# A change to a kernel

A Trainium2 kernel in Tile. Each change is traced through the code before it is run; then its result is given, and at the end why.

## The inputs

From the reference program:

~~~python
kernel_name = 'mk_conv_seq_d2_conv_nchw256_46142e'
def setup_inputs(seed: int = 0):
    np.random.seed(seed)
    _w = jnp.asarray
    def _rec_inputs():
        import jax
        import jax.numpy as jnp
        _gk = jax.random.key(seed)
        x = 7.22e-05 + 1 * jax.random.normal(jax.random.fold_in(_gk, 1), (8, 256, 64, 64), jnp.float32)
        return x
    x = _rec_inputs()
    def _L0_conv_setup():
        import jax, jax.numpy as jnp
        import numpy as np
        B, C, H, W = (8, 256, 64, 64)
        HEADS = 8
        R = 4
        EPS = 1e-06
        key = jax.random.key(seed)
        ks = jax.random.split(key, 6)
        s = lambda k, shape: jax.random.normal(k, shape, jnp.float32) * 0.02
        return {'x': jax.random.normal(ks[0], (B, C, H, W), jnp.float32), 'w_q': s(ks[1], (C, C)), 'w_kv': s(ks[2], (2 * C, C)), 'w_sr': s(ks[3], (C, C, R, R)), 'norm_g': jnp.ones((C,), jnp.float32), 'norm_b': jnp.zeros((C,), jnp.float32), 'w_out': s(ks[4], (C, C)), 'gamma_s': jnp.ones((1,), jnp.float32)}
    _L0_conv_all = _L0_conv_setup()
    _L0_conv_in = {k: v for k, v in _L0_conv_all.items() if k in ('w_q', 'w_kv', 'w_sr', 'norm_g', 'norm_b', 'w_out', 'gamma_s', )}
    del _L0_conv_all
    def _L1_conv_setup():
        import jax, jax.numpy as jnp
        import numpy as np
        DIM = 8
        ATT_EPS = 1e-15
        BN_EPS = 1e-06
        def _relu_linear_att(ms, H, W):
            B = ms.shape[0]
            d = DIM
            qkv = ms.reshape(B, -1, 3 * d, H * W).transpose(0, 1, 3, 2)
            q = jax.nn.relu(qkv[..., :d])
            k = jax.nn.relu(qkv[..., d:2 * d])
            v = qkv[..., 2 * d:]
            v = jnp.pad(v, ((0, 0), (0, 0), (0, 0), (0, 1)), constant_values=1.0)
            kv = jnp.einsum('bhnd,bhne->bhde', k, v)
            out = jnp.einsum('bhnd,bhde->bhne', q, kv)
            out = out[..., :-1] / (out[..., -1:] + ATT_EPS)
            return out.transpose(0, 1, 3, 2).reshape(B, -1, H, W)
        key = jax.random.key(seed)
        ks = jax.random.split(key, 6)
        B, C, H, W = (8, 256, 64, 64)
        td = 256
        return {'x': jax.random.normal(ks[0], (B, C, H, W), jnp.float32), 'w_qkv': jax.random.normal(ks[1], (3 * td, C), jnp.float32) * 0.05, 'w_dw': jax.random.normal(ks[2], (3 * td, 1, 5, 5), jnp.float32) * 0.05, 'w_pw': jax.random.normal(ks[3], (96, 8, 8), jnp.float32) * 0.05, 'w_proj': jax.random.normal(ks[4], (C, 2 * td), jnp.float32) * 0.05, 'bn_gamma': jnp.ones((C,), jnp.float32), 'bn_beta': jnp.zeros((C,), jnp.float32), 'bn_mean': jnp.zeros((C,), jnp.float32), 'bn_var': jnp.ones((C,), jnp.float32)}
    _L1_conv_all = _L1_conv_setup()
    _L1_conv_in = {k: v for k, v in _L1_conv_all.items() if k in ('w_qkv', 'w_dw', 'w_pw', 'w_proj', 'bn_gamma', 'bn_beta', 'bn_mean', 'bn_var', )}
    del _L1_conv_all
    return {
        "x": x,
        "L0_conv_w_q": _L0_conv_in["w_q"],
        "L0_conv_w_kv": _L0_conv_in["w_kv"],
        "L0_conv_w_sr": _L0_conv_in["w_sr"],
        "L0_conv_norm_g": _L0_conv_in["norm_g"],
        "L0_conv_norm_b": _L0_conv_in["norm_b"],
        "L0_conv_w_out": _L0_conv_in["w_out"],
        "L0_conv_gamma_s": _L0_conv_in["gamma_s"],
        "L1_conv_w_qkv": _L1_conv_in["w_qkv"],
        "L1_conv_w_dw": _L1_conv_in["w_dw"],
        "L1_conv_w_pw": _L1_conv_in["w_pw"],
        "L1_conv_w_proj": _L1_conv_in["w_proj"],
        "L1_conv_bn_gamma": _L1_conv_in["bn_gamma"],
        "L1_conv_bn_beta": _L1_conv_in["bn_beta"],
        "L1_conv_bn_mean": _L1_conv_in["bn_mean"],
        "L1_conv_bn_var": _L1_conv_in["bn_var"],
    }
~~~

## The kernel

This version passes the check below. Parts that the changes do not touch are left out, as marked.

~~~python
from contextlib import ExitStack
from types import SimpleNamespace
import concourse.bass as bass
import concourse.tile as tile
from concourse import mybir
from concourse._compat import with_exitstack
from concourse.masks import make_identity
F32 = mybir.dt.float32
AF = mybir.ActivationFunctionType
ALU = mybir.AluOpType
AX = mybir.AxisListType
P = 128
C = 256
HH = WW = 64
HW = HH * WW
R = 4
NB = HH // R
NK = NB * NB
HEADS = 8
D0 = C // HEADS
D1 = 8
NH = P // D1
KS = 5
QB = 512
NG = HW // QB
LN_EPS = 1e-6
BN_EPS = 1e-6
ATT_EPS = 1e-15
E_BUFS = 12
SUM_MAX = 1e17
INVERSE_MAX = 1e25
PW = WW + KS - 1
RS = 16
NS = HH // RS
BR = QB // WW
PE_TAPS = 6
@with_exitstack
def general(
    ctx: ExitStack,
    tc: tile.TileContext,
    x: bass.AP,
    w_sr: bass.AP,
# ... lines 43 to 53 left out
):
    nc = tc.nc
    B = x.shape[0]
    const = ctx.enter_context(tc.tile_pool(name="g_const", bufs=1))
    xpool = ctx.enter_context(tc.tile_pool(name="g_xpool", bufs=2))
    one = ctx.enter_context(tc.tile_pool(name="g_one", bufs=1))
    two = ctx.enter_context(tc.tile_pool(name="g_two", bufs=2))
    psum = ctx.enter_context(tc.tile_pool(name="g_psum", bufs=1, space=bass.MemoryType.PSUM))
    def bank(name):
        return psum.tile([P, 512], F32, tag="mm", name=name, bufs=4)
    def load_x(b):
        xt = xpool.tile([P, 2, HW], F32, tag="x", name=f"x_g")
        src = x[b].rearrange("(c p) n -> p c n", p=P)
        for i in range(4):
            n = HW // 4
            nc.sync.dma_start(xt[:, :, i * n : (i + 1) * n], src[:, :, i * n : (i + 1) * n])
        return xt
    def load(src, name):
        t = const.tile(list(src.shape), F32, tag=name, name=name)
        nc.sync.dma_start(t, src)
        return t
    wsr = const.tile([P, 2, R * R, C], F32, tag="wsr", name="wsr")
# ... lines 76 to 87 left out
    ident = const.tile([P, P], F32, tag="ident", name="ident")
    make_identity(nc, ident)
    mean_w = const.tile([P, P], F32, tag="mean_w", name="mean_w")
    nc.vector.memset(mean_w, 1.0 / C)
    mhalf = const.tile([P, 2], F32, tag="mhalf", name="mhalf")
    nc.vector.memset(mhalf, -0.5)
    wbd = const.tile([P, 6, P], F32, tag="wbd", name="wbd")
# ... lines 95 to 101 left out
    taps = list(range(KS * KS))
    dve_taps, pe_taps = taps[: len(taps) - PE_TAPS], taps[len(taps) - PE_TAPS :]
    wtap = const.tile([P, 2, PE_TAPS, P], F32, tag="wtap", name="wtap")
    for t in range(2):
        for i, tap in enumerate(pe_taps):
            nc.vector.tensor_scalar_mul(wtap[:, t, i], wbd[:, t], wdw[:, t, tap : tap + 1])
    bn = const.tile([P, 3, 2], F32, tag="bn", name="bn")
# ... lines 109 to 113 left out
    nc.vector.tensor_sub(shift, vec[:, 3], shift)
    def steps(todo):
        for _ in todo:
            pass
    def keys_values(b, xt, kk, vv):
        taps_x = xt.rearrange("p c (i r j s) -> p c i r j s", r=R, s=R, j=WW // R)
        xr = two.tile([P, 2, NK], F32, tag="e", name=f"xr_g", bufs=4)
        for oc in range(2):
            ps = bank(f"sr_g_{oc}")[:, :NK]
            n = 0
            for ci in range(2):
                for tap in range(R * R):
# ... lines 126 to 133 left out
                    if n % 8 == 0:
                        yield
            nc.scalar.copy(xr[:, oc], ps)
        mean = bank(f"mean_g")[:, :NK]
        for ci in range(2):
# ... lines 139 to 142 left out
        sq = two.tile([P, 2, NK], F32, tag="e", name=f"sq_g", bufs=4)
# ... lines 144 to 156 left out
        rstd = two.tile([P, 2, 2], F32, tag="rstd", name=f"rstd_g")
        nc.vector.tensor_scalar_add(rstd[:, 0], var[:, 0:2], LN_EPS)
        nc.gpsimd.tensor_tensor(rstd[:, 1], rstd[:, 0], mhalf, ALU.pow)
        wide = two.tile([P, 2, P], F32, tag="e", name=f"wide_g", bufs=4)
        nc.scalar.copy(wide, rstd[:, 1].unsqueeze(2).to_broadcast([P, 2, P]))
        yield
        rs = bank(f"rs_g")[:, :NK]
        for kc in range(2):
            nc.tensor.matmul(rs[:, kc * P : (kc + 1) * P], wide[:, kc], ident, start=True, stop=True)
        yield
        for ci in range(2):
# ... lines 168 to 172 left out
        for oc in range(2):
            ps = bank(f"k_g_{oc}")[:, :NK]
            for ci in range(2):
                nc.tensor.matmul(
                    ps, wkv[:, ci, oc * P : (oc + 1) * P], xr[:, ci], start=(ci == 0), stop=(ci == 1)
                )
            nc.scalar.copy(kk[:, oc], ps)
        yield
        for kc in range(2):
            ps = bank(f"v_g_{kc}")[:, :C]
            for ci in range(2):
                nc.tensor.matmul(
                    ps, xr[:, ci, kc * P : (kc + 1) * P], wkv[:, ci, C:], start=(ci == 0), stop=(ci == 1)
                )
            nc.scalar.copy(vv[:, kc], ps)
        yield
    def layer0(b, xt):
        kk = one.tile([P, 2, NK], F32, tag="kk", name=f"kk_g")
        vv = one.tile([P, 2, C], F32, tag="vv", name=f"vv_g")
        yield from keys_values(b, xt, kk, vv)
        def queries(g, c):
            ps = bank(f"q_g_{g}_{c}")
            for ci in range(2):
                nc.tensor.matmul(
                    ps,
                    wq[:, ci, c * P : (c + 1) * P],
                    xt[:, ci, g * QB : (g + 1) * QB],
                    start=(ci == 0),
                    stop=(ci == 1),
                )
            qs = two.tile([P, QB], F32, tag="q", name=f"q_g_{g}_{c}")
            nc.scalar.mul(qs, ps, D0**-0.5)
            return qs
        def scores(w):
            g, c, h, bp = w["at"]
            rows = slice(h * D0, (h + 1) * D0)
            u = f"g_{g}_{c}_{h}_{bp}"
            sc = psum.tile([P, 2, NK], F32, tag="sc", name=f"sc_{u}", bufs=2)
            for j in range(2):
                blk = 2 * bp + j
                nc.tensor.matmul(
                    sc[:, j], w["q"][rows, blk * P : (blk + 1) * P], kk[rows, c], start=True, stop=True
                )
            nmax = two.tile([P, 2], F32, tag="nmax", name=f"nmax_{u}")
            nc.vector.tensor_reduce(nmax, sc, AX.X, ALU.max, negate=True)
            w["e"] = two.tile([P, 2, NK], F32, tag="e", name=f"e_{u}", bufs=4)
            for j in range(2):
                nc.scalar.activation(
# ... lines 221 to 223 left out
                    bias=nmax[:, j : j + 1],
                    accum_out=w["sums"][:, 2 * bp + j, h : h + 1],
                )
        def turned(w):
            u = "_".join(map(str, w["at"]))
            pt = bank(f"et_g_{u}").rearrange("p (k j n) -> p k j n", k=2, j=2)
            for kc in range(2):
                for j in range(2):
                    nc.tensor.transpose(pt[:, kc, j], w["e"][:, j, kc * P : (kc + 1) * P], ident)
            w["et"] = two.tile([P, 2, 2, P], F32, tag="et", name=f"et_g_{u}", bufs=3)
            nc.scalar.copy(w["et"], pt)
        def valued(w):
            g, c, h, bp = w["at"]
            if h == bp == 0:
                w["group"]["av"] = psum.tile([P, 4, 4, D0], F32, tag="av", name=f"av_g_{g}_{c}")
# ... lines 239 to 248 left out
        def normed(w):
            u = f"g_{w['at'][0]}_{w['at'][1]}"
            rsum = two.tile([P, 4, 4], F32, tag="rsum", name=f"rsum_{u}")
            nc.vector.reciprocal(rsum, w["sums"])
            tok = two.tile([P, 4, 4, D0], F32, tag="tok", name=f"tok_{u}", bufs=3)
            nc.vector.tensor_tensor(
                tok, w["group"]["av"], rsum.unsqueeze(3).to_broadcast([P, 4, 4, D0]), ALU.mult
            )
            return tok
        def rows_again(g, c, tok):
            pt = bank(f"a_g_{g}_{c}")
            for blk in range(4):
                nc.tensor.transpose(
                    pt[:, blk * P : (blk + 1) * P], tok[:, blk].rearrange("p h d -> p (h d)"), ident
                )
            a = two.tile([P, QB], F32, tag="att", name=f"att_g_{g}_{c}")
            nc.scalar.copy(a, pt)
            return a
        def added(g, att):
            cols = slice(g * QB, (g + 1) * QB)
            for oc in range(2):
                ps = bank(f"o_g_{g}_{oc}")
                for c in range(2):
                    nc.tensor.matmul(
                        ps, wout[:, c, oc * P : (oc + 1) * P], att[c], start=(c == 0), stop=(c == 1)
                    )
                nc.vector.scalar_tensor_tensor(
                    xt[:, oc, cols], ps, gam[:, 0:1], xt[:, oc, cols], ALU.mult, ALU.add
                )
        order = [(g, c, h, bp) for g in range(HW // QB) for c in range(2) for h in range(4) for bp in range(2)]
        per = 8
        work, q, att, toks = {}, {0: queries(0, 0)}, {}, {}
        for n in range(len(order) + 6):
            if n < len(order):
                g, c, h, bp = order[n]
                if n % per == 0:
                    u = f"g_{g}_{c}"
                    sums = two.tile([P, 4, 4], F32, tag="sums", name=f"sums_{u}")
# ... lines 287 to 305 left out
    def qkv_strip(b, xt, chunk, s, made):
        u = f"g_{chunk}_{s}"
        st = two.tile([P, RS + 4, PW], F32, tag="strip", name=f"strip_{u}", bufs=4)
# ... lines 309 to 315 left out
        lo, hi = max(s * RS - 2, 0), min((s + 1) * RS + 2, HH)
        n_pieces = -(-(hi - lo) // BR)
        cuts = [lo + (hi - lo) * i // n_pieces for i in range(n_pieces + 1)]
        for r0, r1 in zip(cuts, cuts[1:]):
# ... lines 320 to 332 left out
            yield
    def tap_view(st, tap, row, rows):
        dy, dx = tap // KS, tap % KS
        return st[:, row + dy : row + dy + rows, dx : dx + WW]
    def depthwise(st, dw, chunk, which):
        for i, tap in enumerate(which):
            src, w = tap_view(st, tap, 0, RS), wdw[:, chunk, tap : tap + 1]
            if i == 0:
                nc.vector.tensor_scalar_mul(dw, src, w)
            else:
                nc.vector.scalar_tensor_tensor(dw, src, w, dw, ALU.mult, ALU.add)
            yield
    def inside(name, st, func):
        flat = two.tile([P, RS * WW], F32, tag="flat", name=name)
        nc.scalar.activation(
            flat.rearrange("p (r w) -> p r w", w=WW), st[:, 2 : RS + 2, 2 : PW - 2], func
        )
        return flat
    def kv_sums(b, t, s, strips, dws, sums, kvm):
        if s == 0:
            sums[t] = psum.tile([P, 2, C], F32, tag="kv", name=f"kv_g_{t}")
        kv = sums[t]
# ... lines 355 to 357 left out
        for i in range(n_tiles):
# ... lines 359 to 369 left out
            kt = two.tile([P, 2, P], F32, tag="kt", name=f"kt_{u}")
            nc.scalar.activation(kt, pt[:, :, 0], AF.Relu)
            vt = two.tile([P, 2, P + 1], F32, tag="vt", name=f"vt_{u}")
# ... lines 373 to 384 left out
        if s == NS - 1:
            for src in range(2):
                m = one.tile([P, P + NH], F32, tag=f"kvm{t}{src}", name=f"kvm_g_{t}_{src}")
# ... lines 388 to 391 left out
    def apply(b, s, xt, strips, dws, kvm):
# ... lines 393 to 410 left out
        for k in range(RS // BR):
            u = f"g_{s}_{k}"
            att = one.tile([P, 4, QB], F32, tag="att1", name=f"att1_{u}")
            tok = None
            for i in range(QB // P + 1):
                last, tok = tok, None
                if i < QB // P:
                    tok = two.tile([P, 2, 2, P], F32, tag="tok", name=f"tok1_{u}_{i}", bufs=3)
                    den = two.tile([P, 2, 2, 2, NH], F32, tag="den", name=f"den_{u}_{i}")
# ... lines 420 to 445 left out
            for oc in range(2):
# ... lines 447 to 451 left out
                y = two.tile([P, QB], F32, tag="y", name=f"y_{u}_{oc}")
# ... lines 453 to 458 left out
    def layer1(b, xt):
        jobs = [(2 * part + t, s, taps) for t in range(2) for s in range(NS) for part in (1, 2)]
        jobs += [(t, s, dve_taps) for s in range(NS) for t in range(2)]
        sums, kvm = {}, {}
        use, pace, ready, pair = iter(()), 1.0, [], []
        steps(qkv_strip(b, xt, *jobs[0][:2], ready))
        for n, (chunk, s, which) in enumerate(jobs):
            st = ready.pop()
            dw = two.tile([P, RS, WW], F32, tag="dw", name=f"dw_g_{chunk}_{s}", bufs=4)
# ... lines 468 to 489 left out
        for _ in use:
# ... lines 491 to 496 left out
def phase(dy, dx):
    return dy // 2 * 8 + dx // 2 * 4 + dy % 2 * 2 + dx % 2
@with_exitstack
def first_pass(ctx: ExitStack, tc: tile.TileContext, a, fine, planes, x2d, kvd, wtd):
    nc = tc.nc
    B = a.x.shape[0]
    const = ctx.enter_context(tc.tile_pool(name="const", bufs=1))
    xpool = ctx.enter_context(tc.tile_pool(name="xpool", bufs=2))
    two = ctx.enter_context(tc.tile_pool(name="two", bufs=2))
    psum = ctx.enter_context(tc.tile_pool(name="psum", bufs=1, space=bass.MemoryType.PSUM))
    def bank(name):
        return psum.tile([P, 512], F32, tag="mm", name=name, bufs=5)
    def load(src, name):
        t = const.tile(list(src.shape), F32, tag=name, name=name)
        nc.sync.dma_start(t, src)
        return t
    x_tiles = {}
    def load_x(b):
        x_tiles[b] = xpool.tile([P, 2, HW], F32, tag="x", name=f"x_{b}")
        src = a.xp[b].rearrange("(c p) n -> p c n", p=P)
        for s in range(NG):
            cols = slice(s * QB, (s + 1) * QB)
            nc.sync.dma_start(x_tiles[b][:, :, cols], src[:, :, cols])
# ... lines 520 to 528 left out
    ident = const.tile([P, P], F32, tag="ident", name="ident")
    make_identity(nc, ident)
    mean_w = const.tile([P, P], F32, tag="mean_w", name="mean_w")
    nc.vector.memset(mean_w, 1.0 / C)
    ones_w = const.tile([P, D0], F32, tag="ones_w", name="ones_w")
    nc.vector.memset(ones_w, 1.0)
    mhalf = const.tile([P, 2], F32, tag="mhalf", name="mhalf")
    nc.vector.memset(mhalf, -0.5)
    seen = const.tile([P, 4 * B * NG], F32, tag="seen", name="seen")
    vt = const.tile([P, 4, 2, 4, D0 + 1], F32, tag="vt", name="vt")
    nc.gpsimd.memset(vt[:, :, :, :, D0:], 1.0)
    kva = const.tile([P, 2, D0 + 1], F32, tag="kva", name="kva")
    def conv_weights():
        for j in (2, 4, 3, 5, 0, 1):
            n = 6 if j >= 2 else 4
            wd = two.tile([P, 16, 6, 16], F32, tag="wd", name=f"wd_{j}", bufs=1)
# ... lines 545 to 547 left out
            for i in range(8):
                w = two.tile([P, 2, 6 * 16, D1], F32, tag="wb", name=f"wb_{j}_{i}", bufs=1)
# ... lines 550 to 559 left out
    def keys_values(b):
        xt = x_tiles[b]
        ln = lambda name: two.tile([P, 2, NK], F32, tag="ln", name=f"{name}_{b}", bufs=3)
        xr = ln("xr")
        ps = psum.tile([P, QB], F32, tag="sr", name=f"sr_{b}").rearrange("p (o k) -> p o k", o=2)
        taps = sorted((phase(dy, dx), dy * R + dx) for dy in range(R) for dx in range(R))
        for f, tap in taps:
            w = two.tile([P, 2, C], F32, tag="wsr", name=f"wsr_{b}_{f}", bufs=4)
# ... lines 568 to 599 left out
        rstd = two.tile([P, 2, 2], F32, tag="rstd", name=f"rstd_{b}")
# ... lines 601 to 614 left out
        kk = two.tile([P, 2, NK], F32, tag="kk", name=f"kk_{b}")
        vv = two.tile([P, 2, C], F32, tag="vv", name=f"vv_{b}")
        kks[b], vvs[b] = kk, vv
        for oc in range(2):
            ps = bank(f"k_{b}_{oc}")[:, :NK]
            for ci in range(2):
                nc.tensor.matmul(
                    ps, wkv[:, ci, oc * P : (oc + 1) * P], xr[:, ci], start=(ci == 0), stop=(ci == 1)
                )
            nc.scalar.copy(kk[:, oc], ps)
        yield
        for kc in range(2):
            ps = bank(f"v_{b}_{kc}")[:, :C]
            for ci in range(2):
                nc.tensor.matmul(
                    ps, xr[:, ci, kc * P : (kc + 1) * P], wkv[:, ci, C:], start=(ci == 0), stop=(ci == 1)
                )
            nc.scalar.copy(vv[:, kc], ps)
        yield
    def queries(b, s, c):
        ps = bank(f"q_{b}_{s}_{c}")
        for ci in range(2):
            nc.tensor.matmul(
                ps,
                wq[:, ci, c * P : (c + 1) * P],
                x_tiles[b][:, ci, s * QB : (s + 1) * QB],
                start=(ci == 0),
                stop=(ci == 1),
            )
        qs = two.tile([P, QB], F32, tag="q", name=f"q_{b}_{s}_{c}")
        nc.scalar.copy(qs, ps)
        return qs
    def scores(b, s, c, kc, qs):
        scs = [bank(f"sc_{b}_{s}_{c}_{kc}_{h}") for h in range(4)]
        for h in range(4):
            rows = slice(h * D0, (h + 1) * D0)
            nc.tensor.matmul(
                scs[h], kks[b][rows, c, kc * P : (kc + 1) * P], qs[rows], start=True, stop=True
            )
        es = []
        for h in range(4):
            e = two.tile([P, QB], F32, tag="e", name=f"e_{b}_{s}_{c}_{kc}_{h}", bufs=E_BUFS)
            nc.scalar.activation(e, scs[h], AF.Exp, scale=D0**-0.5)
            es.append(e)
        return es
    sums, flats, stages = {}, {}, {}
    def valued(b, s, c, kc, es):
        if kc == 0:
            sums["av"] = psum.tile([P, QB], F32, tag="av", name=f"av_{b}_{s}_{c}")
        for h in range(4):
            cols = slice(h * D0, (h + 1) * D0)
            nc.tensor.matmul(
                sums["av"][cols],
                vvs[b][:, kc, c * P + h * D0 : c * P + (h + 1) * D0],
                es[h],
                start=(kc == 0),
                stop=(kc == 1),
            )
    def joined(es0, es1):
        for h in range(4):
            nc.gpsimd.tensor_tensor(es0[h], es0[h], es1[h], ALU.add)
    def counted(b, s, c, es):
        sums["den"] = psum.tile([P, QB], F32, tag="den", name=f"den_{b}_{s}_{c}")
        for h in range(4):
            nc.tensor.matmul(sums["den"][h * D0 : (h + 1) * D0], ones_w, es[h], start=True, stop=True)
    def normed(b, s, c):
        av, den = sums["av"], sums["den"]
        i = 2 * ((b * NG + s) * 2 + c)
        att = two.tile([P, QB], F32, tag="att", name=f"att_{b}_{s}_{c}", bufs=4)
        r = two.tile([P, QB], F32, tag="rden", name=f"rden_{b}_{s}_{c}")
        nc.scalar.copy(att, av)
        nc.vector.reciprocal(r, den)
        nc.vector.tensor_mul(att, att, r)
        nc.scalar.activation(den, den, AF.Copy, accum_out=seen[:, i : i + 1])
        nc.scalar.activation(den, r, AF.Copy, accum_out=seen[:, i + 1 : i + 2])
        return att
    def added(b, s, att, oc):
        xt, cols = x_tiles[b], slice(s * QB, (s + 1) * QB)
        ps = bank(f"o_{b}_{s}_{oc}")
        for c in range(2):
            nc.tensor.matmul(ps, wout[:, c, oc * P : (oc + 1) * P], att[c], start=(c == 0), stop=(c == 1))
        nc.vector.scalar_tensor_tensor(
            xt[:, oc, cols], ps, gam[:, 0:1], xt[:, oc, cols], ALU.mult, ALU.add
        )
        nc.sync.dma_start(x2d[b][oc * P : (oc + 1) * P, cols], xt[:, oc, cols])
    def new_stage(b, s):
        st = two.tile([P, 6, 2, NB + 1, NB + 1], F32, tag="stage", name=f"stage_{b}_{s}")
        row, col = (0 if s // 4 else NB), (0 if s // 2 % 2 else NB)
        v = st.rearrange("p j f y x -> p (j f) y x")
        nc.gpsimd.memset(v[:, :, row], 0.0)
        nc.gpsimd.memset(v[:, :, :, col], 0.0)
        return st
    def interior(st, s):
        y, x = s // 4, s // 2 % 2
        return st[:, :, :, y : y + NB, x : x + NB]
    def qkv(b, s, st, j):
        ps = bank(f"qkv_{b}_{s}_{j}")
        for ci in range(2):
            nc.tensor.matmul(
                ps,
                wqkv[:, ci, j * P : (j + 1) * P],
                x_tiles[b][:, ci, s * QB : (s + 1) * QB],
                start=(ci == 0),
                stop=(ci == 1),
            )
        dst, src = interior(st, s)[:, j], ps.rearrange("p (f y x) -> p f y x", f=2, y=NB)
        if j < 2:
            nc.scalar.copy(dst, src)
        else:
            if j == 2:
                flats[b, s] = two.tile([P, 4, QB], F32, tag="flat", name=f"flat_{b}_{s}", bufs=1)
            flat = flats[b, s][:, j - 2]
            if j % 2:
                nc.vector.tensor_copy(flat, ps)
            else:
                nc.scalar.copy(flat, ps)
            nc.vector.tensor_copy(dst, flat.rearrange("p (f y x) -> p f y x", f=2, y=NB))
        cls, al = s // 2, s % 2
        nc.sync.dma_start(
# ... lines 734 to 737 left out
    def turned(b, s, i):
        pt = bank(f"kvt_{b}_{s}_{i}").rearrange("p (j d) -> p j d", j=4)
        for j in range(4):
            nc.tensor.transpose(pt[:, j], flats[b, s][:, j, i * P : (i + 1) * P], ident)
        if i == 0:
            kts[b, s] = two.tile([P, 4, 2, P], F32, tag="kt", name=f"kt_{b}_{s}", bufs=1)
        nc.scalar.activation(kts[b, s][:, i], pt[:, 0:2], AF.Relu)
        nc.vector.tensor_copy(vt[:, i, :, :, :D0], pt[:, 2:4].rearrange("p t (j d) -> p t j d", j=4))
    def summed(b, s):
        kt = kts.pop((b, s))
        kv = bank(f"kv_{b}_{s}")[:, : 2 * (D0 + 1)].rearrange("p (t e) -> p t e", t=2)
        for i in range(4):
            for t in range(2):
                for j in range(4):
                    cols = slice(j * D0, (j + 1) * D0)
                    nc.tensor.matmul(
                        kv[cols, t],
                        kt[:, i, t, cols],
                        vt[:, i, t, j],
                        start=(i == t == 0),
                        stop=(i == 3),
                        skip_group_check=True,
                    )
        if s == 0:
            nc.vector.tensor_copy(kva, kv)
        else:
            nc.vector.tensor_add(kva, kva, kv)
        if s == NG - 1:
            m = two.tile([P, 2, P + NH], F32, tag="kvm", name=f"kvm_{b}", bufs=1)
            spread_sums(nc, m, msk, kva)
            nc.sync.dma_start(kvd[b], m)
    weights = conv_weights()
    for _ in keys_values(0):
        pass
    load_x(1)
    order = [(b, s, c, kc) for b in range(B) for s in range(NG) for c in range(2) for kc in range(2)]
    q, es, att, fill = {0: queries(0, 0, 0)}, {}, {}, []
    ahead = iter(())
    def after(b, s):
        def make_out(oc):
            return lambda: added(b, s, [att[b, s, 0], att[b, s, 1]], oc)
        def make_qkv(j):
            def go():
                if j == 2:
                    stages[b, s] = new_stage(b, s)
                qkv(b, s, stages[b, s], j)
            return go
        def make_turned(i):
            return lambda: turned(b, s, i)
# ... lines 787 to 792 left out
        ]
    n_all = len(order)
    for n in range(n_all + 7):
        m = n - 1
# ... lines 797 to 799 left out
        if 0 <= m < n_all:
            valued(*order[m], es[m])
            if order[m][3] == 1:
                counted(*order[m][:3], es.pop(m - 1))
                es.pop(m)
                att[order[m][:3]] = normed(*order[m][:3])
        if n < n_all and kc == 1:
            joined(es[n - 1], es[n])
        if n >= 10 and (n - 10) % 4 == 0:
            summed((n - 10) // 4 // NG, (n - 10) // 4 % NG)
        if n < n_all and kc == 0 and n + 2 < n_all:
            q.pop(n // 2 - 1, None)
            q[n // 2 + 1] = queries(*order[n + 2][:3])
        if n >= 6 and (n - 6) % 4 == 0 and (n - 6) // 4 < B * NG:
            fill += after((n - 6) // 4 // NG, (n - 6) // 4 % NG)
        next(weights, None)
        if n < n_all:
            b, at = n // 32, n % 32
            if b + 1 < B:
                if at == 10 and b > 0:
                    load_x(b + 1)
                if at == 12:
                    ahead = keys_values(b + 1)
                if 12 <= at < 20:
                    next(ahead)
                    next(ahead)
                elif at >= 20:
                    next(ahead, None)
        if fill:
            for f in fill.pop(0):
                f()
    for _ in weights:
        pass
    both = const.tile([P, 2], F32, tag="both", name="both")
    nc.vector.tensor_reduce(both, seen.rearrange("p (n k) -> p k n", k=2), AX.X, ALU.add)
    total = bank("total")[:, :2]
    nc.tensor.matmul(total, mean_w, both, start=True, stop=True)
    fits = const.tile([P, 4], F32, tag="fits", name="fits")
    nc.vector.tensor_scalar(fits[:, 0:1], total[:, 0:1], SUM_MAX / C, None, ALU.is_le)
# ... lines 839 to 841 left out
def spread_sums(nc, m, msk, kva):
    for t in range(m.shape[1]):
        nc.vector.tensor_tensor(
            m[:, t, :P].rearrange("p (j e) -> p j e", e=D0),
            msk.rearrange("p (j e) -> p j e", e=D0),
            kva[:, t : t + 1, :D0].to_broadcast([P, 4, D0]),
            ALU.mult,
        )
        nc.vector.tensor_scalar_mul(m[:, t, P:], msk[:, ::D1], kva[:, t, D0:])
@with_exitstack
def second_pass(ctx: ExitStack, tc: tile.TileContext, a, planes, wtd, repd):
    nc = tc.nc
    B = a.x.shape[0]
    const = ctx.enter_context(tc.tile_pool(name="const2", bufs=1))
    two = ctx.enter_context(tc.tile_pool(name="two2", bufs=2))
    psum = ctx.enter_context(tc.tile_pool(name="psum2", bufs=1, space=bass.MemoryType.PSUM))
    def bank(name):
        return psum.tile([P, 512], F32, tag="mm", name=name, bufs=7)
    units = [(t, k, b) for t in range(2) for k in range(4) for b in range(B)]
    wt, data, cells = {}, {}, {}
    def load_weights(u, src):
        t, k, b = units[u]
        w = two.tile([P, 4, 6 * P], F32, tag="w", name=f"w_{t}_{k}_{src}", bufs=4)
        nc.sync.dma_start(w, wtd[2 + 2 * src + t][:, 4 * k : 4 * k + 4])
        wt[t, k, src] = w
    def load_data(u, src):
        t, k, b = units[u]
        d = two.tile([P, 4, (NB + 1) ** 2], F32, tag="d", name=f"d_{u}_{src}", bufs=6)
        nc.sync.dma_start(d, planes[b, 2 + 2 * src + t][4 * k : 4 * k + 4].rearrange("g p e -> p g e"))
        data[u, src] = d.rearrange("p g (y x) -> p g y x", x=NB + 1)
    def paired(u, src):
        d = data.pop((u, src))
        c = two.tile([P, 3, 4, (NB + 1) * NB // 2], F32, tag="c", name=f"c_{u}_{src}", bufs=3)
        v = c.rearrange("p n g (y x) -> p n g y x", x=NB // 2)
        d0, d1, d2 = (d[:, :, :, i : i + NB - 1 : 2] for i in range(3))
        nc.vector.tensor_sub(v[:, 0], d0, d1)
        nc.vector.tensor_sub(v[:, 1], d2, d1)
        nc.gpsimd.tensor_copy(v[:, 2], d1)
        cells[u, src] = c
    for src in range(2):
        load_weights(0, src)
        load_data(0, src)
    msk = const.tile([P, D0], F32, tag="msk", name="msk")
    nc.sync.dma_start(msk, a.mask4)
    rep_w = const.tile([P, P], F32, tag="rep_w", name="rep_w")
    nc.sync.dma_start(rep_w, a.replicate)
    vts = []
    for i in range(2):
        vts.append(const.tile([P, 2, 16, D0 + 1], F32, tag=f"vt{i}", name=f"vt{i}"))
        nc.gpsimd.memset(vts[i][:, :, :, D0:], 1.0)
    load_data(1, 0)
    load_data(1, 1)
    made, state = {}, {}
    def convolve(u, src):
        t, k, b = units[u]
        c, w = cells.pop((u, src)), wt[t, k, src]
        ps = [bank(f"cv_{u}_{src}_{i}") for i in range(3)]
        for g in range(4):
            for i in range(3):
                for da in range(2):
                    n = 2 * da + i if i < 2 else 4 + da
                    nc.tensor.matmul(
                        ps[i][:, g * P : (g + 1) * P],
                        c[:, i, g, da * (NB // 2) : da * (NB // 2) + P],
                        w[:, g, n * P : (n + 1) * P],
                        start=(da == 0),
                        stop=(da == 1),
                    )
        both = two.tile([P, QB], F32, tag="both", name=f"both_{u}_{src}")
        nc.scalar.copy(both, ps[2])
        if src == 0:
            made[u] = (two.tile([P, 2, 16, D0], F32, tag="kt", name=f"kt_{u}"), vts[u % 2])
        split = lambda ap: ap.rearrange("p (g f o) -> p g f o", g=4, f=16)
        for i in range(2):
            dst = made[u][src][:, i, :, :D0].rearrange("p f (g o) -> p g f o", g=4)
            if src == 0:
                s = two.tile([P, QB], F32, tag="s", name=f"s_{u}_{i}", bufs=3)
                nc.vector.tensor_add(s, ps[i], both)
                nc.scalar.activation(dst, split(s), AF.Relu)
            else:
                nc.vector.tensor_add(dst, split(ps[i]), split(both))
    def summed(u):
        kt, vt = made.pop(u)
        kv = psum.tile([P, QB], F32, tag="kv", name=f"kv_{u}")[:, : D0 + 1]
        for i in range(32):
            cols = slice(i % 4 * D0, (i % 4 + 1) * D0)
            nc.tensor.matmul(
                kv[cols], kt[:, i // 16, i % 16], vt[:, i // 16, i % 16], start=(i < 4), stop=(i >= 28)
            )
        m = two.tile([P, D0 + 4], F32, tag="m", name=f"m_{u}")
        nc.vector.tensor_mul(m[:, :D0], msk, kv[:, :D0])
        nc.vector.tensor_scalar_mul(m[:, D0:], msk[:, ::D1], kv[:, D0:])
        state["m"] = (u, m)
    def replicated():
        u, m = state.pop("m")
        t, k, b = units[u]
        ps = bank(f"rep_{u}")[:, : D0 + 4]
        nc.tensor.matmul(ps, rep_w, m, start=True, stop=True)
        r = two.tile([P, D0 + 4], F32, tag="rep", name=f"rep_{u}")
        nc.scalar.copy(r, ps)
        nc.sync.dma_start(repd[b, t][k], r)
    paired(0, 0)
    paired(0, 1)
    for u in range(len(units)):
        for src in range(2):
            convolve(u, src)
            if u + 2 < len(units):
                load_data(u + 2, src)
            if u + 1 < len(units):
                paired(u + 1, src)
            if units[u][2] == 4 and u + 8 < len(units):
                load_weights(u + 4, src)
            if u > 0:
                if src == 0:
                    summed(u - 1)
                else:
                    replicated()
    summed(len(units) - 1)
    replicated()
@with_exitstack
def third_pass(ctx: ExitStack, tc: tile.TileContext, a, planes, x2d, kvd, wtd, repd, out):
    nc = tc.nc
    B = a.x.shape[0]
    const = ctx.enter_context(tc.tile_pool(name="const3", bufs=1))
    two = ctx.enter_context(tc.tile_pool(name="two3", bufs=2))
    psum = ctx.enter_context(tc.tile_pool(name="psum3", bufs=1, space=bass.MemoryType.PSUM))
    def bank(name):
        return psum.tile([P, 512], F32, tag="mm", name=name, bufs=8)
    wt, data, reps, kvms = {}, {}, {}, {}
    units = [(b, half) for b in range(B) for half in range(2)]
    def load_data(u, i):
        b, half = units[u]
        t, k = i // 4, i % 4
        d = two.tile([P, 4, 9 * (NB + 1)], F32, tag="d", name=f"d_{b}_{half}_{t}_{k}", bufs=5)
        at = 8 * (NB + 1) * half
        nc.sync.dma_start(
            d, planes[b, t][4 * k : 4 * k + 4, :, at : at + 9 * (NB + 1)].rearrange("g p e -> p g e")
        )
        data[u, i] = d.rearrange("p g (y x) -> p g y x", x=NB + 1)
    def load_sums(b):
        kvms[b] = two.tile([P, 2, P + NH], F32, tag="kvm", name=f"kvm_{b}")
        nc.sync.dma_start(kvms[b], kvd[b])
        reps[b] = two.tile([P, 2, 4, D0 + 4], F32, tag="reps", name=f"reps_{b}")
        for t in range(2):
            nc.sync.dma_start(reps[b][:, t], repd[b, t].rearrange("k p n -> p k n"))
    for i in range(8):
        if i < 4:
            load_data(0, i)
        w = const.tile([P, 4, 512], F32, tag=f"w{i}", name=f"w{i}")
        nc.sync.dma_start(w, wtd[i // 4][:, 4 * (i % 4) : 4 * (i % 4) + 4])
        wt[i] = w
        if i == 0:
            load_sums(0)
            pix = const.tile([P, 16], F32, tag="pix", name="pix")
            nc.sync.dma_start(pix, a.pixel)
    vec = const.tile([P, 6, 2], F32, tag="vec", name="vec")
    nc.sync.dma_start(vec, a.vecs)
    wproj = const.tile([P, 4, C], F32, tag="wproj", name="wproj")
    nc.sync.dma_start(wproj, a.w_proj)
    ident = const.tile([P, P], F32, tag="ident", name="ident")
    make_identity(nc, ident)
    mhalf = const.tile([P, 2], F32, tag="mhalf", name="mhalf")
    nc.vector.memset(mhalf, -0.5)
    bn = const.tile([P, 3, 2], F32, tag="bn", name="bn")
# ... lines 1006 to 1012 left out
    def scaled(u):
        b, half = units[u]
        tok = two.tile([P, 16, 2, P], F32, tag="tok", name=f"tok_{b}_{half}")
        toks[u] = tok
        def convolved(i):
            t, k = i // 4, i % 4
            d = data.pop((u, i))
            ps = bank(f"cv_{b}_{half}_{i}")
            for g in range(4):
                for n in range(4):
                    da, db = n // 2, n % 2
                    nc.tensor.matmul(
                        ps[:, g * P : (g + 1) * P].rearrange("p (y x) -> p y x", x=NB),
                        wt[i][:, g, n * P : (n + 1) * P],
                        d[:, g, da : da + 8, db : db + NB],
                        start=(n == 0),
                        stop=(n == 3),
# ... lines 1030 to 1032 left out
            q = two.tile([P, 4, P], F32, tag="qg", name=f"qg_{b}_{half}_{i}", bufs=3)
            nc.scalar.activation(q, ps.rearrange("p (g n) -> p g n", g=4), AF.Relu)
            bd = two.tile([P, 4, P + 16], F32, tag="bd", name=f"bd_{b}_{half}_{i}", bufs=3)
            rep = reps[b][:, t, k]
# ... lines 1037 to 1052 left out
        def applied(i, q, bd):
            t, k = i // 4, i % 4
            den = two.tile([P, 2, 4, 16], F32, tag="deng", name=f"deng_{b}_{half}_{i}")
            pns = []
            for j in range(2):
                pn = bank(f"ng_{b}_{half}_{i}_{j}").rearrange("p (h n) -> p h n", h=2)
                for h in range(2):
                    nc.tensor.matmul(
                        pn[:, h, : P + 16], q[:, 2 * j + h], bd[:, 2 * j + h], start=True, stop=True
                    )
                nc.vector.tensor_scalar_add(den[:, 0, 2 * j : 2 * j + 2], pn[:, :, P : P + 16], ATT_EPS)
                pns.append(pn)
            nc.vector.reciprocal(den[:, 1], den[:, 0])
            for j in range(2):
# ... lines 1067 to 1072 left out
                )
        last = None
        for i in range(8):
            now = yield from convolved(i)
            if i + 4 < 8:
                load_data(u, i + 4)
            elif u + 1 < len(units):
                load_data(u + 1, i - 4)
            if last is not None:
                applied(i - 1, *last)
            last = now
            yield
        applied(7, *last)
        yield
    def projected(u):
        b, half = units[u]
        kvm, tok = kvms[b], toks[u]
        at = 8 * (NB + 1) * half
        dst = out[b].rearrange("(c p) n -> p c n", p=P)
        y = two.tile([P, 2, HW // 2], F32, tag="y", name=f"y_{b}_{half}", bufs=1)
        yv = y.rearrange("p c (y a i x b j) -> p c a b i j y x", y=8, a=2, i=2, x=NB, b=2, j=2)
        def loads(cls):
            raw = two.tile([P, 2, 4, 8 * (NB + 1)], F32, tag="raw", name=f"raw_{b}_{half}_{cls}")
            lo = (NB + 1) * (cls // 2) + at
            for t in range(2):
                nc.sync.dma_start(
                    raw[:, t],
                    planes[b, t].rearrange("g (k i f) e -> g k i f e", k=4, i=D1)[
                        :, cls, :, :, lo : lo + 8 * (NB + 1)
                    ],
                )
            xs = two.tile([P, 2, 4, P], F32, tag="xs", name=f"xs_{b}_{half}_{cls}")
# ... lines 1105 to 1112 left out
        def flat(cls, raw):
            q = two.tile([P, 2, 4, P], F32, tag="q", name=f"q_{b}_{half}_{cls}")
            col = cls % 2
            src = raw.rearrange("p t f (y x) -> p t f y x", x=NB + 1)
            for t in range(2):
                nc.scalar.activation(
                    q[:, t].rearrange("p f (y x) -> p f y x", x=NB),
                    src[:, t, :, :, col : col + NB],
                    AF.Relu,
                )
            return q
        def applied(cls, f, q):
            u = f"{b}_{half}_{cls}_{f}"
            den = two.tile([P, 2, 2, NH], F32, tag="den", name=f"den_{u}")
            pn = bank(f"n_{u}").rearrange("p (t n) -> p t n", t=2)
            for t in range(2):
                nc.tensor.matmul(pn[:, t, : P + NH], q[:, t, f], kvm[:, t], start=True, stop=True)
            nc.vector.tensor_scalar_add(den[:, 0], pn[:, :, P : P + NH], ATT_EPS)
            nc.vector.reciprocal(den[:, 1], den[:, 0])
            tr = two.tile([P, 2, P], F32, tag="tokr", name=f"tokr_{u}", bufs=3)
# ... lines 1133 to 1139 left out
        def turned(cls, f, tr, att):
            pa = bank(f"at_{b}_{half}_{cls}_{f}").rearrange("p (c n) -> p c n", c=4)
            for t in range(2):
                nc.tensor.transpose(pa[:, t], tr[:, t], ident)
                nc.tensor.transpose(pa[:, 2 + t], tok[:, 4 * cls + f, t], ident)
            nc.scalar.copy(att[:, :, f], pa)
        def proj(cls, att, xs, oc):
            u = f"{b}_{half}_{cls}_{oc}"
# ... lines 1148 to 1156 left out
            z = two.tile([P, 4, P], F32, tag="z", name=f"z_{u}")
# ... lines 1158 to 1170 left out
            if cls == 3:
                cols = slice(half * (HW // 2), (half + 1) * (HW // 2))
                nc.sync.dma_start(dst[:, oc, cols], y[:, oc])
        got = {0: loads(0)}
        flats = {0: flat(0, got[0][0])}
        yield
        jobs, last = [], None
        for cls in range(4):
            att = two.tile([P, 4, 4, P], F32, tag="att", name=f"att_{b}_{half}_{cls}")
            for f in range(4):
                tr = applied(cls, f, flats[cls])
                yield
                if jobs:
                    jobs.pop(0)()
                    yield
                if last is not None:
                    turned(*last)
                    yield
                last = (cls, f, tr, att)
                if f == 0 and cls > 0:
                    p, xs = cls - 1, got.pop(cls - 1)[1]
                    jobs = [lambda p=p, xs=xs, att=was, oc=oc: proj(p, att, xs, oc) for oc in range(2)]
                if f == 1 and cls < 3:
                    got[cls + 1] = loads(cls + 1)
                if f == 2 and cls < 3:
                    flats[cls + 1] = flat(cls + 1, got[cls + 1][0])
            was = att
        turned(*last)
        yield
        yield
        xs = got.pop(3)[1]
        for oc in range(2):
            proj(3, was, xs, oc)
            yield
    for _ in scaled(0):
        pass
    for u in range(len(units)):
        ahead = iter(())
        if u + 1 < len(units):
# ... lines 1210 to 1213 left out
        for _ in projected(u):
# ... lines 1215 to 1218 left out
        for _ in ahead:
# ... lines 1220 to 1222 left out
def kernel_body(ctx: ExitStack, tc: tile.TileContext, a, out):
    nc = tc.nc
    B = a.x.shape[0]
    flag = ctx.enter_context(tc.tile_pool(name="flag", bufs=1))
    fine = flag.tile([P, 1], mybir.dt.int32, tag="fine", name="fine")
    dram = ctx.enter_context(tc.tile_pool(name="dram", bufs=1, space=bass.MemoryType.DRAM))
    def scratch(name, shape):
        return dram.tile(shape, F32, tag=name, name=name)
# ... lines 1231 to 1247 left out
    def place(big, small, d):
        return 4 * d + (small if big else 2 + small)
# ... lines 1250 to 1259 left out
def _layout(np, a):
    def rows(m):
        m = m.reshape((m.shape[0] // P, P) + m.shape[1:])
        return np.ascontiguousarray(np.swapaxes(m, 0, 1))
    def by_part(m):
        m = m.reshape((C // D1, 3, D1) + m.shape[1:])
        return np.swapaxes(m, 0, 1).reshape((3 * C,) + m.shape[3:])
# ... lines 1267 to 1278 left out
    return {
# ... lines 1280 to 1294 left out
        "mask4": np.tile(np.kron(np.eye(4, dtype=np.float32), np.ones((D1, D1), np.float32)), (4, 1)),
        "replicate": np.tile(np.eye(D1, dtype=np.float32), (NH, R * R)),
        "pixel": np.kron(np.eye(R * R, dtype=np.float32), np.ones((D1, 1), np.float32)),
    }
def build(arrays, out_shape):
    import concourse.bacc as _bacc
    nc = _bacc.Bacc("TRN2", target_bir_lowering=False, num_devices=1, dynamic_dma_scratch_size=1024)
    args = {
        n: nc.dram_tensor(f"in_{n}_dram", a.shape, mybir.dt.from_np(a.dtype), kind="ExternalInput").ap()
        for n, a in arrays.items()
    }
    out = nc.dram_tensor("out_0_dram", out_shape, F32, kind="ExternalOutput").ap()
    with tile.TileContext(nc) as tc:
        kernel_body(tc, SimpleNamespace(**args), out)
    return nc
def kernel(**inputs):
    import numpy as np
    from concourse.bass_utils import run_bass_kernel_spmd
    arrays = _layout(np, {n: np.asarray(v) for n, v in inputs.items()})
    nc = build(arrays, arrays["x"].shape)
    r = run_bass_kernel_spmd(nc, [{f"in_{n}_dram": a for n, a in arrays.items()}], core_ids=[0])
    return r.results[0]["out_0_dram"].reshape(inputs["x"].shape)
~~~

## The check

Each version is built for the chip and then run in the instruction-level simulator with its race detector on. The run must end, and the outputs must be finite and agree with the reference within bounds. A version can fail by a data race, a semaphore race, a deadlock, NaN or inf, wrong values, a read of memory that it has not written, or a refusal by the build. The simulator fills memory that was never written with NaN and refuses most reads of bytes that still belong to an earlier tile. Tile gives a tile its slot at its first write; tiles of one tag take their slots in the order in which the code first writes them, while other ready work may be reordered; a deadlock over slots is found when the kernel is built.

## Change 1, to the kernel above

~~~diff
--- before.py
+++ after.py
@@ -856,7 +856,7 @@
     two = ctx.enter_context(tc.tile_pool(name="two2", bufs=2))
     psum = ctx.enter_context(tc.tile_pool(name="psum2", bufs=1, space=bass.MemoryType.PSUM))
     def bank(name):
-        return psum.tile([P, 512], F32, tag="mm", name=name, bufs=7)
+        return psum.tile([P, 512], F32, tag="mm", name=name, bufs=6)
     units = [(t, k, b) for t in range(2) for k in range(4) for b in range(B)]
     wt, data, cells = {}, {}, {}
     def load_weights(u, src):
@@ -891,38 +891,60 @@
         nc.gpsimd.memset(vts[i][:, :, :, D0:], 1.0)
     load_data(1, 0)
     load_data(1, 1)
-    made, state = {}, {}
-    def convolve(u, src):
+    made = {}
+    def convolve(u):
         t, k, b = units[u]
-        c, w = cells.pop((u, src)), wt[t, k, src]
-        ps = [bank(f"cv_{u}_{src}_{i}") for i in range(3)]
-        for g in range(4):
-            for i in range(3):
-                for da in range(2):
-                    n = 2 * da + i if i < 2 else 4 + da
-                    nc.tensor.matmul(
-                        ps[i][:, g * P : (g + 1) * P],
-                        c[:, i, g, da * (NB // 2) : da * (NB // 2) + P],
-                        w[:, g, n * P : (n + 1) * P],
-                        start=(da == 0),
-                        stop=(da == 1),
-                    )
-        both = two.tile([P, QB], F32, tag="both", name=f"both_{u}_{src}")
-        nc.scalar.copy(both, ps[2])
-        if src == 0:
-            made[u] = (two.tile([P, 2, 16, D0], F32, tag="kt", name=f"kt_{u}"), vts[u % 2])
+        c = [cells.pop((u, src)) for src in range(2)]
+        banks = {}
+        for step in range(6):
+            now = []
+            for r in range(2):
+                src, i = (step // 3 + r) % 2, 2 - step % 3
+                if step < 3:
+                    banks[src, i] = bank(f"cv_{u}_{src}_{i}")
+                now.append((r, src, i))
+            for g in range(4):
+                for whole in (True, False):
+                    for r, src, i in now:
+                        da = r if whole else 1 - r
+                        n = 2 * da + i if i < 2 else 4 + da
+                        lo, width = (0, P) if whole else (64 * da, 64)
+                        for m in range(2):
+                            at = da * (NB // 2) + 64 * m
+                            nc.tensor.matmul(
+                                banks[src, i][64 * m : 64 * m + 64, g * P + lo : g * P + lo + width],
+                                c[src][64 * r : 64 * r + 64, i, g, at : at + 64],
+                                wt[t, k, src][64 * r : 64 * r + 64, g, n * P + lo : n * P + lo + width],
+                                start=(step < 3 and g == 0 and whole),
+                                stop=(step >= 3 and g == 3 and not whole),
+                                skip_group_check=True,
+                            )
+            if step < 3:
+                for r, src, i in now:
+                    mark = two.tile([P, 2], F32, tag="mark", name=f"mark_{u}_{src}_{i}")
+                    at = 64 * (1 - r)
+                    nc.scalar.copy(mark, banks[src, i][:, at : at + 3 * P + 1 : 3 * P])
+            yield
+        kt = two.tile([P, 2, 16, D0], F32, tag="kt", name=f"kt_{u}")
+        made[u] = (kt, vts[u % 2])
         split = lambda ap: ap.rearrange("p (g f o) -> p g f o", g=4, f=16)
-        for i in range(2):
-            dst = made[u][src][:, i, :, :D0].rearrange("p f (g o) -> p g f o", g=4)
-            if src == 0:
-                s = two.tile([P, QB], F32, tag="s", name=f"s_{u}_{i}", bufs=3)
-                nc.vector.tensor_add(s, ps[i], both)
-                nc.scalar.activation(dst, split(s), AF.Relu)
-            else:
-                nc.vector.tensor_add(dst, split(ps[i]), split(both))
+        both = []
+        for src in range(2):
+            both.append(two.tile([P, QB], F32, tag="both", name=f"both_{u}_{src}", bufs=4))
+            nc.scalar.copy(both[src], banks[src, 2])
+        for i in (1, 0):
+            for src in range(2):
+                dst = made[u][src][:, i, :, :D0].rearrange("p f (g o) -> p g f o", g=4)
+                if src == 0:
+                    s = two.tile([P, QB], F32, tag="s", name=f"s_{u}_{i}", bufs=3)
+                    nc.vector.tensor_add(s, banks[src, i], both[src])
+                    nc.scalar.activation(dst, split(s), AF.Relu)
+                else:
+                    nc.vector.tensor_add(dst, split(banks[src, i]), split(both[src]))
+        yield
     def summed(u):
         kt, vt = made.pop(u)
-        kv = psum.tile([P, QB], F32, tag="kv", name=f"kv_{u}")[:, : D0 + 1]
+        kv = psum.tile([P, QB], F32, tag="kv", name=f"kv_{u}", bufs=2)[:, : D0 + 1]
         for i in range(32):
             cols = slice(i % 4 * D0, (i % 4 + 1) * D0)
             nc.tensor.matmul(
@@ -931,33 +953,39 @@
         m = two.tile([P, D0 + 4], F32, tag="m", name=f"m_{u}")
         nc.vector.tensor_mul(m[:, :D0], msk, kv[:, :D0])
         nc.vector.tensor_scalar_mul(m[:, D0:], msk[:, ::D1], kv[:, D0:])
-        state["m"] = (u, m)
-    def replicated():
-        u, m = state.pop("m")
+        return m
+    def replicated(u, m):
         t, k, b = units[u]
-        ps = bank(f"rep_{u}")[:, : D0 + 4]
-        nc.tensor.matmul(ps, rep_w, m, start=True, stop=True)
+        ps = psum.tile([P, QB], F32, tag="kv", name=f"rep_{u}", bufs=2)[:, : D0 + 4]
+        for j in range(4):
+            cols = slice(j * D0, (j + 1) * D0)
+            nc.tensor.matmul(ps[cols], rep_w[:, cols], m, start=True, stop=True)
         r = two.tile([P, D0 + 4], F32, tag="rep", name=f"rep_{u}")
         nc.scalar.copy(r, ps)
         nc.sync.dma_start(repd[b, t][k], r)
     paired(0, 0)
     paired(0, 1)
-    for u in range(len(units)):
-        for src in range(2):
-            convolve(u, src)
-            if u + 2 < len(units):
-                load_data(u + 2, src)
-            if u + 1 < len(units):
-                paired(u + 1, src)
-            if units[u][2] == 4 and u + 8 < len(units):
-                load_weights(u + 4, src)
-            if u > 0:
-                if src == 0:
-                    summed(u - 1)
-                else:
-                    replicated()
-    summed(len(units) - 1)
-    replicated()
+    sums = {}
+    for u in range(len(units) + 2):
+        if u < len(units):
+            for src in range(2):
+                if u + 2 < len(units):
+                    load_data(u + 2, src)
+                if units[u][2] == 4 and u + 8 < len(units):
+                    load_weights(u + 4, src)
+            steps = convolve(u)
+            for step in range(3):
+                next(steps)
+        if u > 1:
+            replicated(u - 2, sums.pop(u - 2))
+        if 0 < u <= len(units):
+            sums[u - 1] = summed(u - 1)
+        if u < len(units):
+            for _ in steps:
+                pass
+            for src in range(2):
+                if u + 1 < len(units):
+                    paired(u + 1, src)
 @with_exitstack
 def third_pass(ctx: ExitStack, tc: tile.TileContext, a, planes, x2d, kvd, wtd, repd, out):
     nc = tc.nc
~~~

### Trace

1. The hunks in diff order.
 - `bank` in second_pass: tag `mm` goes from 7 to 6 bufs.
 - `convolve(u)` becomes a generator covering both `src`. Its matmuls use 64 contraction rows and 64 output partitions. There is a new SBUF tag `mark` (2 bufs), and start/stop flags are set per bank.
 - Evacuation moves after all six steps; `both` has 4 bufs.
 - `kv` gets 2 bufs and also serves `rep_{u}`; the rep matmul becomes four column pieces.
 - The driver runs `len(units) + 2` trips, with `replicated` two units late and `paired` at the end of the trip.

2. Space. PSUM is 6 `mm` + 2 `kv` = 8 banks, exactly the number per partition. In SBUF, `both` grows by 2 × 2048 bytes and `mark` is 8 bytes of data per slot. The large tags are w 49152, d 27744 and c 19584 bytes, so the total stays far below 200 KiB.

3. Which row half writes which bank? `src, i = (step // 3 + r) % 2, 2 - step % 3`.
 - Step 0: r=0 writes (0,2), r=1 writes (1,2). Step 1 uses i=1 and step 2 uses i=0.
 - Step 3: r=0 writes (1,2), r=1 writes (0,2). Step 5: r=0 writes (1,0), r=1 writes (0,0).
 So each bank gets row half r=src first and r=1-src three steps later; both halves of K arrive exactly once. Within a step, one bank sees only one row tile.

4. Can two row tiles be in flight on one bank? The Trainium skill's PSUM page says different column tiles may share a bank over disjoint partitions, but different row tiles may not, and Tile gives two TensorE instructions only queue order. Between step 0 and step 3 something else must order them, and `nc.scalar.copy(mark, banks[src, i][:, at : at + 3 * P + 1 : 3 * P])` stands there.
 - For r=0, `at`=64 and the slice 64:449:384 names columns 64 and 448. The last writes of that half are `whole`=False with da=1, lo=64: columns 64..127 at g=0 and 448..511 at g=3, on both m. The read therefore waits for the final matmul of the half even if overlap is judged by element.
 - For r=1, `at`=0 and the columns are 0 and 384; its last writes have da=0, lo=0: 0..63 and 384..447. The same holds.
 - The first step-3 write to that bank is g=0, `whole`, columns 0..127, covering the mark column on each m. It must wait for the ScalarE read.
 The chain PE → ACT → PE orders the two row tiles, for all three i.

5. Does mark read written bytes? All 128 partitions are written by m=0 and m=1, and both columns lie in `whole` ranges. Reading mid-group is a synchronised read, which the hardware allows. The marks are never consumed; their slots are reused by later ScalarE writes under Tile's ordering.

6. Flags. `start=(step < 3 and g == 0 and whole)` fires once per m. With m=0 it clears the bits on quadrants 0 and 1, with m=1 on 2 and 3, so neither clears the other's. At g=0 the False part adds onto columns already set. At g=1..3 the whole write meets clear bits and overwrites; the half write adds. From step 3 all 512 columns are set and everything accumulates. The idea needs the start first in its bank; first_pass `summed` uses the same shape, with `start=(i == t == 0)` and t=1 columns relying on cleared bits, under `skip_group_check=True`.

7. Are the dropped products really zero? Before, each da used all 128 rows and all 128 columns. Now for da=1-r only columns 64·da..64·da+63 are formed. The row layout is needed.
 - third_pass views planes as `g (k i f) e` with k=4 indexed by `cls`, so partition = 32·cls + 4·i + f. In first_pass `cls` = s//2 and the row offset comes from s//4, hence partition half r equals dy//2.
 - `interior` starts at y = s//4 and the pad row is NB or 0. So plane row Y holds image rows 4Y, 4Y+1 for r=0 and 4Y-2, 4Y-1 for r=1.
 - Output rows 4y..4y+3 use five taps. da=0, r=0 (4y, 4y+1) reaches oy 0..3: whole. da=1, r=1 (4y+2, 4y+3) reaches 0..3: whole. da=0, r=1 (4y-2, 4y-1) reaches only oy 0, 1. da=1, r=0 (4y+4, 4y+5) reaches only oy 2, 3.
 - Columns are (f=16, o=8) by `split`; with f in `phase` order, or in plain row order, its top bit is oy//2. Thus oy 0, 1 are columns 0..63 and oy 2, 3 are 64..127, which match lo=0 and lo=64.
 The differences `d0-d1`, `d2-d1` act along x only, so weight combinations over x keep these vertical zeros. The writing of wtd is in conv_weights, which is partly left out; an ordering with dx on top would break this, but `phase` puts dy//2 on top.

8. Operand bounds. `at` peaks at 8+64 = 72 and 72+64 = 136, the extent of `c`. Both operands start at partition 64r and the output at 64m; these are legal tile positions. For n=5, the range ends at 768 = 6P. The widest output range is 384+128 = 512.

9. Generator order. Three `next` calls run steps 0..2; the later loop runs 3..5 and then the evacuation. `made[u]` exists before `summed(u)` at trip u+1. Trip 2 does replicated(0), then summed(1). Trip 64 does replicated(62) and summed(63); trip 65 does replicated(63). Every `repd` cell is written.

10. Slots.
 - `c`, 3 bufs: (u,0) and (u,1) are held through step 5; `paired(u+1, 0)` takes the third and `paired(u+1, 1)` waits for a release by already issued matmuls. No cycle.
 - `d`, 6 bufs: at most u+1 and u+2 are outstanding, 4 tiles.
 - `w`, 4 bufs: at b=4 the next pair replaces the pair last used five units earlier. At u=52 the pair for 56 is loaded; at u=60 the test fails, correctly.
 - `mm`: unit u+1's six tiles wait for unit u's evacuations, none of which waits on u+1.
 - `kv` order is kv_0, rep_0, kv_1, rep_1... `kv_0` is released by the two VectorE multiplies and `rep_0` by the ScalarE copy. `m`, 2 bufs, holds u-2 and u-1; m_{u-2} is consumed just before m_u is needed.

11. Evacuation. Each `tensor_add` has one PSUM input and one SBUF input. `vts[u % 2]` is rewritten two units later, after summed(u) is issued. `made[u][src]` picks kt or vt as before.

12. Replicated. `ps[cols]` with `rep_w[:, cols]` gives output partitions 32j..32j+31 from the same weight columns as before; each start touches one quadrant. Same values, all 128 partitions written before the copy.

13. Weighing. The riskiest access is the second row half's write to an open bank. It is closed by the `mark` copy, whose two columns meet both the last write before and the first write after. The halved products are closed by the plane geometry. The remaining doubt is the unseen weight column order and the mid-group read. No fault was found; the forecast is that the version passes.

Verdict before the run: it passes the check (chance of passing: 86 in 100).

### Result

The version passed the check.

## Why change 1 passed

A near version failed with a data race:

~~~text
PsumBankConflict: PSUM bank conflict (core 0): PE WRITE(cv_0_0_2_16692) and the earlier PE WRITE(cv_0_0_2_16692) both use PSUM bank 0, partitions 0-31, and nothing orders them: the earlier instruction is PE instruction #7568 and engine PE is only synchronized with PE instructions through #7553. PSUM collision: two Tensor Engine matmuls from different row tiles (stationary operands at SBUF partitions 0 and 64, tiling mode 64x64) write the same PSUM bank quadrant (partitions 0-63 and 0-63) without ordering. The PE array runs different row tiles of one tiling mode concurrently; on trn2 this is NRT error 1004 (PSUM_COLLISION) at 4 or more fp32 columns per matmul and silently wrong sums at 1-2 co [cut]
~~~

From that version to this one:

~~~diff
--- before.py
+++ after.py
@@ -28,5 +28,4 @@
 ATT_EPS = 1e-15
 E_BUFS = 12
-AFTER = mybir.DependencyInfo(mybir.DependencyClass.Sync, mybir.DependencyReason.DATA)
 SUM_MAX = 1e17
 INVERSE_MAX = 1e25
@@ -897,5 +896,5 @@
         t, k, b = units[u]
         c = [cells.pop((u, src)) for src in range(2)]
-        banks, last = {}, {}
+        banks = {}
         for step in range(6):
             now = []
@@ -913,5 +912,5 @@
                         for m in range(2):
                             at = da * (NB // 2) + 64 * m
-                            ins = nc.tensor.matmul(
+                            nc.tensor.matmul(
                                 banks[src, i][64 * m : 64 * m + 64, g * P + lo : g * P + lo + width],
                                 c[src][64 * r : 64 * r + 64, i, g, at : at + 64],
@@ -920,10 +919,10 @@
                                 stop=(step >= 3 and g == 3 and not whole),
                                 skip_group_check=True,
-                            ).ins
-                            if step < 3:
-                                last[src, i, m] = ins
-                            elif g == 0 and whole:
-                                for p in range(2):
-                                    tc.add_manual_dep(ins, last[src, i, p].name, AFTER, reason="rows of a bank")
+                            )
+            if step < 3:
+                for r, src, i in now:
+                    mark = two.tile([P, 2], F32, tag="mark", name=f"mark_{u}_{src}_{i}")
+                    at = 64 * (1 - r)
+                    nc.scalar.copy(mark, banks[src, i][:, at : at + 3 * P + 1 : 3 * P])
             yield
         kt = two.tile([P, 2, 16, D0], F32, tag="kt", name=f"kt_{u}")
~~~

The weakest place is the second row half's arrival in a bank that is still accumulating. Bank `cv_0_0_2` takes rows 0–63 at step 0 and rows 64–127 at step 3: two row tiles on the same quadrants.

The deciding rule is on the PSUM skill page and repeated in the message: different row tiles must not access one bank at once, and software must order them. Tile gives two TensorE instructions queue order only.

`nc.scalar.copy(mark, banks[src, i][:, at : at + 3 * P + 1 : 3 * P])` supplies the order. It reads columns 64 and 448 for r=0, or 0 and 384 for r=1. Each pair includes one column of the half's last writes, at g=3. The first step-3 write at g=0 covers columns 0–127 on both `m`, so it must wait for that read. TensorE waits on ScalarE, and ScalarE on the earlier matmuls.

The near version had `tc.add_manual_dep(ins, last[src, i, p].name, AFTER, ...)` instead. Its run named two PE writes to `cv_0_0_2`, with operands at partitions 0 and 64; PE was synchronised with itself only through #7553, short of #7568. Likely the manual edge produced no wait covering that matmul; the message does not say why.

On a chip. No chip run of this version is shown, and a pass in the simulator leaves that open.

The trace in hindsight. Step 4 decided it: it found the row-tile hazard and followed the `mark` columns to the PE–ACT–PE chain.

One bookkeeping slip, in step 10: "m_{u-2} is consumed just before m_u is needed". In trip u, `replicated(u - 2, ...)` runs just before `summed(u - 1)` writes m_{u-1}; m_u is written in trip u+1. The slot conclusion stands. The other counts recompute correctly.

Step 7 rested on the left-out `conv_weights` for the column order. The pass settles that the narrowed products lose nothing the check detects, and that the check accepts the mid-group read.

To carry over. When a change splits a matmul's contraction rows into row tiles that accumulate in one PSUM bank, look for a real wait (here through a cross-engine read) or an explicit drain between the tiles. Check that the ordering read touches the same bank of the same tile and stands between the last write of the first row tile and the first write of the second.
